# A change to a kernel

A Trainium2 kernel in raw Bass. Each change is traced through the code before it is run; then its result is given, and at the end why.

## The inputs

From the reference program:

~~~python
kernel_name = 'mk_prb_d4_jaxref_r8_4963f0'
~~~

The reference program's inputs, by name, type and shape:

~~~text
L0_attn_hidden_states: float32 [2, 2048, 128]
L0_attn_in_proj_w: float32 [128, 512]
L0_attn_conv_w: float32 [256, 4]
L0_attn_conv_b: float32 [256]
L0_attn_x_proj_w: float32 [256, 96]
L0_attn_dt_proj_w: float32 [64, 256]
L0_attn_dt_proj_b: float32 [256]
L0_attn_dt_ln_w: float32 [64]
L0_attn_b_ln_w: float32 [16]
L0_attn_c_ln_w: float32 [16]
L0_attn_A_log: float32 [256, 16]
L0_attn_D_skip: float32 [256]
L0_attn_out_proj_w: float32 [256, 128]
L0_attn_input_ln_w: float32 [128]
L0_attn_pre_moe_ln_w: float32 [128]
L0_attn_gate_w: float32 [128, 512]
L0_attn_up_w: float32 [128, 512]
L0_attn_down_w: float32 [512, 128]
L0_ffn_gate_w: float32 [32, 128]
L0_ffn_expert_gate: float32 [32, 64, 128]
L0_ffn_expert_up: float32 [32, 64, 128]
L0_ffn_expert_down: float32 [32, 128, 64]
L0_ffn_shared_gate_w: float32 [64, 128]
L0_ffn_shared_up_w: float32 [64, 128]
L0_ffn_shared_down_w: float32 [128, 64]
L1_attn_attention_mask: int32 [4, 512]
L1_attn_Wk: float32 [128, 128]
L1_attn_bk: float32 [128]
L1_attn_Wka: float32 [128, 128]
L1_attn_bka: float32 [128]
L1_attn_Wv: float32 [128, 128]
L1_attn_bv: float32 [128]
L1_attn_gamma: float32 [128]
L1_attn_beta: float32 [128]
L1_ffn_router_w: float32 [128, 4]
L1_ffn_router_b: float32 [4]
L1_ffn_load_balancer: float32 [4]
L1_ffn_sw_w1: float32 [128, 512]
L1_ffn_sw_w3: float32 [128, 512]
L1_ffn_sw_w2: float32 [512, 128]
L1_ffn_me_eq_w: float32 [128, 128]
L1_ffn_me_eq_b: float32 [128]
L1_ffn_me_wv: float32 [128, 128]
L1_ffn_me_bv: float32 [128]
L1_ffn_me_wo: float32 [128, 128]
L1_ffn_me_bo: float32 [128]
L1_ffn_me_c1w: float32 [128, 256]
L1_ffn_me_c1b: float32 [256]
L1_ffn_me_c2w: float32 [256, 128]
L1_ffn_me_c2b: float32 [128]
L1_ffn_ce_syn_w: float32 [128, 128]
L1_ffn_ce_syn_b: float32 [128]
L1_ffn_ce_wv: float32 [128, 128]
L1_ffn_ce_bv: float32 [128]
L1_ffn_ce_wo: float32 [128, 128]
L1_ffn_ce_bo: float32 [128]
L1_ffn_ce_n1g: float32 [128]
L1_ffn_ce_n1b: float32 [128]
L1_ffn_ce_f1w: float32 [128, 256]
L1_ffn_ce_f1b: float32 [256]
L1_ffn_ce_f2w: float32 [256, 128]
L1_ffn_ce_f2b: float32 [128]
L1_ffn_ce_n2g: float32 [128]
L1_ffn_ce_n2b: float32 [128]
L1_ffn_ce_gen_w: float32 [128, 128]
L1_ffn_ce_gen_b: float32 [128]
L1_ffn_ml_w1: float32 [128, 512]
L1_ffn_ml_b1: float32 [512]
L1_ffn_ml_w2: float32 [512, 128]
L1_ffn_ml_b2: float32 [128]
L2_attn_qkv_w: float32 [384, 128]
L2_attn_proj_w: float32 [128, 128]
L2_attn_proj_b: float32 [128]
L2_attn_curvature: float32 [1, 4, 1, 1]
L2_ffn_weight: float32 [128, 128]
L3_attn_Wq: float32 [128, 128]
L3_attn_bq: float32 [128]
L3_attn_Wk: float32 [128, 128]
L3_attn_bk: float32 [128]
L3_attn_Wv: float32 [128, 128]
L3_attn_bv: float32 [128]
L3_attn_Wo: float32 [128, 128]
L3_attn_bo: float32 [128]
L3_ffn_Wq: float32 [128, 512]
L3_ffn_Wkv: float32 [128, 1024]
L3_ffn_Ws: float32 [128, 8]
L3_ffn_Wo: float32 [8, 64, 128]
L3_ffn_bo: float32 [8, 128]
~~~

## The kernel

This version passes the check below. Parts that the changes do not touch are left out, as marked.

~~~python
from contextlib import ExitStack, contextmanager
import numpy as np
import concourse.bass as bass
from concourse import mybir
F32 = mybir.dt.float32
BF16 = mybir.dt.bfloat16
ALU = mybir.AluOpType
ACT = mybir.ActivationFunctionType
AX = mybir.AxisListType
B, S, D = 2, 2048, 128
T = B * S
CH = 512
NC = T // CH
CPB = S // CH
NT = T // 128
D_INNER, D_STATE, DT_RANK, K_CONV = 256, 16, 64, 4
# ... lines 17 to 19 left out
        self.at, n = {}, 0
# ... lines 21 to 70 left out
    def sb(self, name, shape, dt=F32):
        return self.stack.enter_context(self.nc.sbuf_tensor(f"{self.name}_{name}", shape, dt))
# ... lines 73 to 77 left out
def wait(eng, sem, value, alone=None):
# ... lines 79 to 81 left out
class Steps:
    def __init__(self, eng, sem):
        self.eng, self.sem, self.base, self.k = eng, sem, 0, 0
# ... lines 85 to 89 left out
    def loop(self, n, per):
        base = self.base + self.k
# ... lines 92 to 95 left out
        self.base, self.k = base + n * per, 0
# ... lines 97 to 107 left out
def norm(nc, name, src, dst, mean_w, eps, center=True, gain=None, shift=None, rows=128):
    with Scope(nc, name) as sc:
        sq = sc.sb("sq", [rows, T])
        rstd = sc.sb("rstd", [rows, T])
        ps = sc.ps("ps", [128, NC * CH])
        mean_ready, centred, squared = sc.sem("mean_ready"), sc.sem("centred"), sc.sem("squared")
        var_ready, ln_done, rstd_ready = sc.sem("var_ready"), sc.sem("ln_done"), sc.sem("rstd_ready")
        normed, scaled = sc.sem("normed"), sc.sem("scaled")
        act_waits, dve_waits = sc.sem("act_waits"), sc.sem("dve_waits")
        acc = ps[0:rows, :]
        with nc.Block() as block:
# ... lines 119 to 139 left out
            def _(dve):
# ... lines 141 to 144 left out
                with dve.Fori(0, NC) as c:
                    wait(dve, rstd_ready, c + 1)
                    base = dst if center else src
# ... lines 148 to 155 left out
def linear(nc, name, jobs):
    with Scope(nc, name) as sc:
# ... lines 158 to 160 left out
        before = []
# ... lines 162 to 170 left out
        with nc.Block() as block:
# ... lines 172 to 182 left out
            def _(act):
                for j, job in enumerate(jobs):
                    if job["by"] != "act":
                        continue
                    with act.Fori(0, B) as b:
                        with act.Fori(0, CPB) as k:
                            wait(act, ready, b * CPB + k + (j * NC + 1))
                            act.activation(place(job, b, k), ps[0:rows(job), bass.ds(b * S + k * CH, CH)],
                                           job.get("func", ACT.Identity), bias=job.get("bias", 0.0),
                                           scale=job.get("scale", 1.0)).then_inc(act_done, 1)
# ... lines 193 to 202 left out
                                ins = dve.scalar_tensor_tensor(out=place(job, b, k), in0=bank, scalar=job["bias"],
                                                               in1=job["add"][:, bass.ds(b * S + k * CH, CH)],
                                                               op0=ALU.add, op1=ALU.add)
# ... lines 206 to 209 left out
                                ins = dve.tensor_scalar(place(job, b, k), bank, job["bias"], None, ALU.add)
# ... lines 211 to 213 left out
def expert_blocks(nc, name, src, blocks, weights, dst, resid, bias=None):
# ... lines 215 to 217 left out
    with Scope(nc, name) as sc:
# ... lines 219 to 224 left out
        with nc.Block() as block:
# ... lines 226 to 247 left out
            def _(act):
                with act.Fori(0, NC) as c:
                    for j, blk in enumerate(blocks):
# ... lines 251 to 253 left out
                        act.activation(g_sb[0:m[j], j % 2, :], g_ps[0:m[j], j % 2, :], blk["func"],
                                       bias=blk.get("bias", 0.0)).then_inc(act_done, 1)
# ... lines 256 to 340 left out
def selective_scan(nc, dt, xs, zs, bc, bc_sel, A, D_skip, ident):
    NSEG = S // SEG
    with Scope(nc, "scan") as sc:
# ... lines 344 to 357 left out
        with nc.Block() as block:
# ... lines 359 to 392 left out
            def _(act):
                with act.Fori(0, B * NSEG) as g:
                    with act.Fori(0, D_STATE) as n:
                        for k in range(2):
                            wait(act, scanned, u(g, n, k) + 1)
                            act.activation(dA[:, k, :], dt[:, k, bass.ds(g * SEG, SEG)], ACT.Exp,
                                           scale=A[:, bass.ds(n + k * D_STATE, 1)]).then_inc(decay_ready, 1)
# ... lines 400 to 460 left out
def build(nc, io):
    Scope.ended = []
    with ExitStack() as top:
        def keep(name, shape, dt=F32):
            return top.enter_context(nc.sbuf_tensor(name, shape, dt))
# ... lines 466 to 511 left out
        mm = pe.matmul(ps[:, t * n:(t + 1) * n], src[:, t * 128:(t + 1) * 128], w, start=True, stop=True)
# ... lines 513 to 523 left out
def spread_weights(nc, name, w, e, wT, ident_b):
    with Scope(nc, name) as sc:
        parts = sc.sb("parts", [128, NT, 3 * e], BF16)
        rest = sc.sb("rest", [128, NT, e])
        ps = sc.ps("ps", [128, T], BF16)
        own, parts_done, turned, copied = sc.sem("dve_step"), sc.sem("parts_done"), sc.sem("turned"), sc.sem("copied")
# ... lines 530 to 550 left out
def route_groups(nc, src, router, tri, w):
    groups, kept, k = 8, 4, 8
    with Scope(nc, "route0") as sc:
# ... lines 554 to 556 left out
        top8, total = sc.sb("top8", [128, NT, 8]), sc.sb("total", [128, NT, 1])
# ... lines 558 to 560 left out
        with nc.Block() as block:
# ... lines 562 to 569 left out
            def _(dve):
# ... lines 571 to 588 left out
                dve.tensor_tensor(w, w, total[:, :, :].to_broadcast([128, NT, NE0]), ALU.mult).then_inc(maxed, 1)
# ... lines 590 to 593 left out
        W = {k: p.view(wt, k) for k in p.at}
# ... lines 595 to 604 left out
def cumulative_attention(nc, x, e, keys, values, one):
    with Scope(nc, "cumulative") as sc:
# ... lines 607 to 609 left out
        with nc.Block() as block:
            @block.scalar
            def _(act):
                steps = Steps(act, act_steps)
                act.preload_act_table_set("natural_log_exp_and_others")
                for c in range(NC):
# ... lines 616 to 618 left out
                    act.activation(cols(inv, c), cols(inv, c), ACT.Exp, scale=-1.0).then_inc(inverted, 1)
# ... lines 620 to 636 left out
def route_softmax(nc, src, router, biases, ones_row, tri, w):
    with Scope(nc, "route1") as sc:
        logit, sel, rank, ex = (sc.sb(n, [128, NT, NE1]) for n in ("logit", "sel", "rank", "ex"))
        gt, eq = (sc.sb(n, [128, NT, NE1, NE1]) for n in ("gt", "eq"))
        top, total = sc.sb("top", [128, NT, 1]), sc.sb("total", [128, NT, 1])
# ... lines 642 to 645 left out
        with nc.Block() as block:
# ... lines 647 to 653 left out
            def _(act):
                act.wait_ge(shifted, 1)
                act.activation(ex[:, :, :], rank[:, :, :], ACT.Exp).then_inc(exped, 1)
            @block.vector
            def _(dve):
# ... lines 659 to 668 left out
                dve.tensor_tensor(rank[:, :, :], logit[:, :, :], top[:, :, :].to_broadcast([128, NT, NE1]),
                                  ALU.subtract).then_inc(shifted, 1)
# ... lines 671 to 675 left out
def weighted_sum(nc, name, x, consts, product, wT):
    n = len(consts) + 1
    with Scope(nc, name) as sc:
# ... lines 679 to 682 left out
        sel, lhsT, src, bias = product
        with nc.Block() as block:
# ... lines 685 to 693 left out
            def _(act):
                with act.Fori(0, NC) as c:
                    wait(act, out_ready, c + 1)
                    act.activation(o_sb[:, :], o_ps[:, :], ACT.Identity, bias=bias).then_inc(out_copied, 1)
# ... lines 698 to 709 left out
def linear_attention(nc, x, xn, C, W):
    with Scope(nc, "l1a") as sc:
        h, keys, values, e = (sc.sb(n, [128, T]) for n in ("h", "keys", "values", "e"))
        norm(nc, "ln_attn", xn, h, C["ones"], C["eps5"], gain=W["gamma"], shift=W["beta"])
        root = float(np.float32(1.0 / np.sqrt(D)))
# ... lines 715 to 744 left out
def four_experts(nc, x, xn, C, W, sel, ident_b):
    with Scope(nc, "l1f") as sc:
# ... lines 747 to 751 left out
        def part(name, j):
            return W[name][:, j * 128:(j + 1) * 128]
        expert_blocks(nc, "e013", xn, [
            dict(gate=part("sw1", j), up=part("sw3", j), func=ACT.Silu, down=part("sw2", j), sel=pick[0]) for j in range(4)] + [
            dict(gate=part("me_c1", j), bias=W["me_c1b"][:, j:j + 1], func=ACT.Gelu, down=part("me_c2", j), sel=pick[1])
            for j in range(2)] + [
            dict(gate=part("ml1", j), bias=W["ml_b1"][:, j:j + 1], func=ACT.Gelu, down=part("ml2", j), sel=pick[3])
            for j in range(4)], wT, x, x)
        s, h2, r = sc.sb("s", [128, T]), sc.sb("h2", [128, T]), sc.sb("r", [128, 2, T])
        linear(nc, "syn", [dict(terms=[(W["ce_syn"], xn)], dst=s, by="act", bias=W["ce_synb"])])
        norm(nc, "ln_n1", s, h2, C["ones"], C["eps5"], gain=W["n1g"], shift=W["n1b"])
        linear(nc, "f1", [dict(terms=[(part("f1", j), h2)], dst=r[:, j, :], by="act", func=ACT.Relu, bias=W["f1b"][:, j:j + 1])
                          for j in range(2)])
        linear(nc, "f2", [dict(terms=[(part("f2", j), r[:, j, :]) for j in range(2)], dst=s, by="dve", bias=W["f2b"], add=h2)])
# ... lines 766 to 769 left out
ST = S // 128
BIG = 1e9
def token_major(nc, name, src, w, n, dst):
    per = CH // n
    with Scope(nc, name) as sc:
        ps = sc.ps("ps", [128, NT * n])
        made, copied = sc.sem("made"), sc.sem("copied")
        with nc.Block() as block:
# ... lines 778 to 784 left out
            def _(act):
                for q in range(NT // per):
                    act.wait_ge(made, q + 1)
                    act.activation(dst[:, q * per:(q + 1) * per, :],
                                   ps[:, q * CH:(q + 1) * CH].rearrange("p (t n) -> p t n", n=n), ACT.Copy).then_inc(copied, 1)
def head_inputs(nc, xn, W, cos, sin, jobs):
    steps_of = [(j, c) for j in range(len(jobs)) for c in range(NC)]
    total = len(steps_of)
    names = ("projected", "rotated", "squared", "summed", "timed", "clipped", "rooted", "scaled", "act_step", "high", "rested", "mid",
             "low", "t_high", "t_rested", "t_mid", "t_low", "stored", "dve_step")
# ... lines 795 to 801 stand in the diff
        a_ps, t_ps, n_ps = (sc.ps(n, [128, 2, CH]) for n in ("a_ps", "t_ps", "n_ps"))
        def part(tile, n, q):
            j, c = steps_of[n]
            return tile[:, j, q, c * CH:(c + 1) * CH]
        def slot(k, eng_steps):
            for step, lag in eng_steps:
                if 0 <= k - lag < total:
                    step(k - lag)
        with nc.Block() as block:
            @block.tensor
            def _(pe):
                def project(n):
                    j, c = steps_of[n]
                    if n >= 2:
                        pe.wait_ge(rotated, n - 1)
                    pe.matmul(a_ps[:, n % 2, :], jobs[j]["w"], cols(xn, c), start=True, stop=True)
                    pe.matmul(t_ps[:, n % 2, :], jobs[j]["ws"], cols(xn, c), start=True, stop=True).then_inc(projected, 1)
                def norms(n):
                    pe.wait_ge(squared, n + 1)
                    if n >= 2:
                        pe.wait_ge(clipped, n - 1)
                    pe.matmul(n_ps[:, n % 2, :], W["blocks8"], sq[:, n % 2, :], start=True, stop=True).then_inc(summed, 1)
                for k in range(-1, total):
                    slot(k, ((project, -1), (norms, 0)))
            @block.scalar
            def _(act):
                act.preload_act_table_set("natural_log_exp_and_others")
                steps = Steps(act, act_step)
                def square(n):
# ... lines 831 to 858 stand in the diff
                def rotate(n):
# ... lines 860 to 870 stand in the diff
                        dve.wait_ge(scaled, n - 3)
                    dve.tensor_scalar(f[:, n % 4, :], n_ps[:, n % 2, :], 1e-24, None, ALU.max).then_inc(clipped, 1)
# ... lines 873 to 904 stand in the diff
                for j, job in enumerate(jobs):
                    sp.wait_ge(low, NC * (j + 1))
                    for at, q in enumerate(job["stack"]):
                        sp.dma_start(job["dram"][:, at, :, :], parts[:, j, q, :]).then_inc(stored, 16)
                    sp.wait_ge(t_low, NC * (j + 1))
                    for at, q in enumerate(job["stack"]):
                        sp.dma_start(job["t_dram"][:, at, 0, :], t_parts[hyp_rows, j, q, :]).then_inc(stored, 16)
                sp.wait_ge(stored, 2 * NP * 16 * len(jobs))
def store_rows(nc, name, m, n, dram, ident_b, negate):
    with Scope(nc, name) as sc:
        parts, rest = sc.sb("parts", [128, 3, n], BF16), sc.sb("rest", [128, n])
        turned_sb = sc.sb("turned", [128, 3, 2, 128], BF16)
        ps = sc.ps("ps", [128, 3, 2, 128], BF16)
        own, split, turned, copied, stored = (sc.sem(k) for k in ("dve_step", "split", "turned_", "copied", "stored"))
        pieces = [(o, min(128, n - o)) for o in range(0, n, 128)]
        with nc.Block() as block:
            @block.vector
            def _(dve):
# ... lines 923 to 925 left out
                steps(dve.tensor_copy(parts[:, 0, :], m))
                steps(dve.tensor_tensor(rest[:, :], m, parts[:, 0, :], ALU.subtract))
                steps(dve.tensor_copy(parts[:, 1, :], rest[:, :]))
                dve.tensor_tensor(parts[:, 2, :], rest[:, :], parts[:, 1, :], ALU.subtract).then_inc(split, 1)
                dve.wait_ge(turned, 3)
                for k, (o, w) in enumerate(pieces):
                    dve.tensor_copy(turned_sb[0:w, :, k, :], ps[0:w, :, k, :]).then_inc(copied, 1)
            @block.tensor
            def _(pe):
                pe.wait_ge(split, 1)
                for q in range(3):
                    for k, (o, w) in enumerate(pieces):
                        mm = pe.transpose(ps[0:w, q, k, :], parts[:, q, o:o + w], ident_b)
                    mm.then_inc(turned, 1)
            @block.sync
            def _(sp):
                sp.wait_ge(copied, len(pieces))
                for q in range(3):
                    for k, (o, w) in enumerate(pieces):
# ... lines 945 to 948 left out
def load_stacks(sp, q_dst, k_dst, qd, kd, head, b, sem, rows=HD, at=0):
# ... lines 950 to 955 left out
def causal_pass(nc, name, loads, rows, pairs, head0, values, o_dram, z_dram, mask_b, ident_b, chain=None):
    nh = 2 * len(STEPS)
    SP_RING, P_RING = 3, 4
    with Scope(nc, name) as sc:
# ... lines 960 to 970 left out
        with nc.Block() as block:
# ... lines 972 to 998 left out
            def _(pe):
                pe.sem_inc(summed, nh)
                def score(hp, n):
                    qc, st, lo = STEPS[n // 2]
                    slot = n % SP_RING
# ... lines 1004 to 1037 left out
            def _(act):
# ... lines 1039 to 1042 left out
                with act.Fori(0, pairs) as hp:
                    for n in range(nh):
# ... lines 1045 to 1047 left out
                        act.activation(P[:, n % P_RING, :, lo:CH], s_ps[:, n % SP_RING, :, lo:CH], ACT.Exp).then_inc(exped, 1)
# ... lines 1049 to 1062 left out
def paired_pass(nc, name, loads, rows, pairs, head0, values, o_dram, z_dram, mask_b, ident_b, ext):
    nh = 2 * len(STEPS)
    SP_RING, P_RING, M_RING, PER_N = 2, 4, 3, 2
# ... lines 1066 to 1070 left out
    with Scope(nc, name) as sc:
# ... lines 1072 to 1079 left out
        v_ready, filled, cleared = sc.sem("v_ready"), sc.sem("filled"), sc.sem("cleared")
# ... lines 1081 to 1086 left out
        with nc.Block() as block:
            @block.sync
            def _(sp):
# ... lines 1090 to 1096 left out
                sp.wait_ge(cleared, 4)
# ... lines 1098 to 1181 left out
            def _(act):
                for hp in range(pairs):
                    for n in range(nh):
# ... lines 1185 to 1188 left out
                        act.activation(P[:, n % P_RING, :, lo:CH], s_ps[:, n % SP_RING, :, lo:CH], ACT.Exp).then_inc(exped, 1)
            @block.vector
            def _(dve):
                for tile in (q[:, :, :, :], k[:, :, :, :], qm[:, :, :], km[:, :, :]):
                    dve.memset(tile, 0.0).then_inc(cleared, 1)
# ... lines 1194 to 1216 left out
def causal_attention(nc, x, xn, C, W, io, ident_b, masks):
    with Scope(nc, "l2") as sc:
# ... lines 1219 to 1231 left out
        with Scope(nc, "l2p") as rot:
            cos, sin = rot.sb("cos", [128, S]), rot.sb("sin", [128, S])
# ... lines 1234 to 1272 left out
def hyperbolic(nc, C, W, loads, m, m_hyp, values, o_dram, z_dram, io, ident_b, masks):
    least = float(np.float32(1.0 + 1e-7))
    rows = 54
    with Scope(nc, "hyp") as sc:
# ... lines 1277 to 1291 left out
        def chain(sc2, P, s_ps):
# ... lines 1293 to 1298 left out
            cosh_done, scaled = sc2.sem("arccosh"), sc2.sem("scaled")
            own_a, exp_raw = sc2.sem("act_step"), sc2.sem("exp_raw")
            RING = 3
# ... lines 1302 to 1318 left out
            def dve_part(dve, hp, nh, scored, exped, collect):
# ... lines 1320 to 1323 left out
                def clip(n):
# ... lines 1325 to 1334 left out
                def scale(n):
# ... lines 1336 to 1340 left out
                    ins.then_inc(scaled, 1)
                def shift(n):
# ... lines 1343 to 1345 left out
                    dve.tensor_tensor(u[:, n % 4, :, lo:], u[:, n % 4, :, lo:], mb[:, qc, 2 * half:2 * half + 2, lo:],
                                      ALU.subtract).then_inc(shifted, 1)
# ... lines 1348 to 1371 left out
            def act_part(act, pairs, nh, scored, exped, summed):
# ... lines 1373 to 1376 left out
                def root(hp, n):
# ... lines 1378 to 1381 left out
                    act.activation(at, at, ACT.Exp, scale=0.5).then_inc(rooted, 1)
                def cosh(hp, n):
# ... lines 1384 to 1386 left out
                    act.activation(at, at, ACT.Ln).then_inc(cosh_done, 1)
                def score(hp, n):
                    lo = STEPS[n // 2][2]
                    at = u[:, n % 4, :, lo:]
                    act.wait_ge(scaled, hp * nh + (n + 1))
                    steps(act.activation(at, at, ACT.Ln))
                    act.activation(at, at, ACT.Exp, scale=-1.0).then_inc(logged, 1)
                def exps(hp, n):
# ... lines 1395 to 1397 left out
                    act.activation(P[:, n % 4, :, lo:], u[:, n % 4, :, lo:], ACT.Exp).then_inc(exp_raw, 1)
                steps = Steps(act, own_a)
                with steps.loop(pairs, 2 * nh + 1) as hp:
                    steps(act.activation(roots[:, :], W["hyp_root"][:, bass.ds(hp * 2, 2)], ACT.Copy))
                    for f in (root, cosh, score):
                        f(hp, 0)
                        f(hp, 1)
                    for n in range(0, nh, 2):
                        for f, at in ((root, n + 2), (exps, n), (cosh, n + 2), (score, n + 2)):
# ... lines 1407 to 1412 left out
def column_softmax_sums(nc, qd, kd, r_dram, xn, side_weights, side_dram):
    NHD, G, RING, E_RING, LAG = B * 16, 8, 3, 12, 11
    HALF = S // 2
# ... lines 1416 to 1418 left out
    with Scope(nc, "cs") as sc:
        q, k = sc.sb("q", [128, 2, S], BF16), sc.sb("k", [128, 2, S], BF16)
        E = sc.sb("E", [128, E_RING, 2, HALF])
        neg, z = sc.sb("neg", [128, 2, G, 2]), sc.sb("z", [128, 2, G, 2])
        low, gap = sc.sb("low", [128, G, 1]), sc.sb("gap", [128, G, 2])
        total, w = sc.sb("total", [128, G, 1]), sc.sb("w", [128, 2, G, 2])
        r_sb = sc.sb("r_sb", [128, 2, CH])
        side_sb = sc.sb("side_sb", [128, 2, 3, CH])
        s_ps, r_ps, side_ps = sc.ps("s_ps", [128, RING, HALF]), sc.ps("r_ps", [128, CH]), sc.ps("side_ps", [128, CH])
# ... lines 1428 to 1434 stand in the diff
        summed, r_copied, own, cleared = sc.sem("summed"), sc.sem("r_copied"), sc.sem("pool_step"), sc.sem("cleared")
        lowered, totalled, inverted = sc.sem("lowered"), sc.sem("totalled"), sc.sem("inverted")
        sp_waits, pool_waits = sc.sem("sp_waits"), sc.sem("pool_waits")
        n_dma = 4 * NP
        class Segment:
            def __init__(self, it, n_heads):
                self.n, self.it = n_heads, it
                self.head0 = 0 if it is None else FIRST
            def count(self, per_head, n):
                at = self.head0 * per_head + n
                return at if self.it is None else self.it * (LOOP * per_head) + at
            def tiles(self):
                return range(self.n * ST)
            def slot(self, t, ring, per_tile=1):
                return (self.head0 * ST * per_tile + t) % ring
# ... lines 1450 to 1453 left out
        with nc.Block() as block:
            @block.sync
            def _(sp):
                def get(it, p):
                    head = it * 2 + p
                    for base in (0, 64):
                        for slot in range(NP):
                            at = slice(base + slot * HD, base + (slot + 1) * HD)
                            for dst, src, stack in ((q, qd, Q_STACK), (k, kd, K_STACK)):
                                sp.dma_start(dst[at, p, :].rearrange("x (c e t) -> x c e t", c=16, e=1),
                                             src[stack[slot], :, :, bass.ds(head, 1), :]).then_inc(loaded[p], 16)
                def put(it, p):
                    wait(sp, r_copied, it * 2 + (p + 1), sp_waits)
                    sp.dma_start(r_dram[bass.ds(it * 2 + p, 1), :].rearrange("e (j n) -> (e j) n", j=4), r_sb[0:128:32, p, :])\
                      .then_inc(r_stored[p], 16)
                def put_side(it, p):
                    wait(sp, side_copied, it * 6 + (3 * p + 3), sp_waits)
                    tile = it * 2 + p
                    for kind, dram in enumerate(side_dram[:2]):
                        sp.dma_start(dram[:, :, bass.ds(tile * 128, 128)], side_sb[:, p, kind, :].rearrange("d (j t) -> d j t", t=128))\
# ... lines 1474 to 1480 stand in the diff
                    for p in range(2):
                        wait(sp, scored, (it * 2 + (p + 1)) * (2 * ST), sp_waits)
                        get(it + 1, p)
                        put_side(it, p)
                        put(it, p)
                for p in range(2):
                    put_side(NHD // 2 - 1, p)
# ... lines 1488 to 1492 left out
            def _(pe):
                def score(seg, t, h):
                    p, i, u = (t // ST) % 2, t % ST, 2 * t + h
                    if i == 0 and h == 0:
                        pe.wait_ge(loaded[p], seg.count(8 * n_dma, (t // ST // 2 + 1) * 16 * n_dma))
                    pe.wait_ge(exped, seg.count(2 * ST, u + 1))
                    for c in range(2):
                        half = slice(64 * c, 64 * c + 64)
                        at = slice((2 * h + c) * CH, (2 * h + c + 1) * CH)
                        mm = pe.matmul(s_ps[:, seg.slot(u, RING, 2), c * CH:(c + 1) * CH], k[half, p, i * 128:(i + 1) * 128],
                                       q[half, p, at], start=True, stop=True)
                    mm.then_inc(scored, 1)
                def add_up(seg, t):
                    i, g = t % ST, (t // G) % 2
                    pe.wait_ge(w_ready, seg.count(ST // G, t // G + 1))
                    if i == 0 and (seg.it is not None or t // ST >= 1):
                        pe.wait_ge(r_copied, seg.count(1, t // ST))
                    for a in range(4):
                        weight = w[:, g, t % G, a // 2:a // 2 + 1].to_broadcast([128, 32])
                        mm = pe.matmul(r_ps[32 * a:32 * a + 32, :], weight,
# ... lines 1513 to 1531 stand in the diff
                        score(seg, t, 1)
# ... lines 1533 to 1539 stand in the diff
                    add_up(last, t)
            @block.scalar
            def _(act):
                def emit(seg):
                    for t in seg.tiles():
                        j, g = t % G, (t // G) % 2
                        if seg.it is not None or t >= E_RING:
                            act.wait_ge(summed, seg.count(ST, t - E_RING + 1))
                        for h in range(2):
                            u = 2 * t + h
# ... lines 1550 to 1557 stand in the diff
                            act.activation(side_sb[:, e % 2, kind, :], side_ps[:, :], ACT.Copy).then_inc(side_copied, 1)
                        if j == G - 1:
                            act.wait_ge(gap_ready, seg.count(ST // G, t // G + 1))
                            act.activation(gap[:, :, :], gap[:, :, :], ACT.Exp).then_inc(gap_exped, 1)
# ... lines 1562 to 1567 stand in the diff
                    wait(pool, sem, value, pool_waits)
                def stage(seg, e):
                    lasting(side_made, seg.count(3, 3 * e + 3))
                    pool.tensor_copy(side_x[:, e % 2, :], xn[:, bass.ds(seg.count(128, e * 128), 128)]).then_inc(side_staged, 1)
                def join(seg, n):
                    g = n % 2
                    lasting(lowered, seg.count(ST // G, n + 1))
                    if seg.it is not None or n:
                        lasting(w_ready, seg.count(ST // G, n))
                    pool.tensor_tensor(gap[:, :, :], low[:, :, :].to_broadcast([128, G, 2]), neg[:, g, :, :],
                                       ALU.subtract).then_inc(gap_ready, 1)
                    lasting(gap_exped, seg.count(ST // G, n + 1))
                    steps(pool.tensor_tensor(z[:, g, :, :], z[:, g, :, :], gap[:, :, :], ALU.mult))
                    pool.tensor_tensor(total[:, :, :], z[:, g, :, 0:1], z[:, g, :, 1:2], ALU.add).then_inc(totalled, 1)
                    lasting(inverted, seg.count(ST // G, n + 1))
                    if seg.it is not None or n >= 2:
                        lasting(summed, seg.count(ST, n * G - G))
                    pool.tensor_tensor(w[:, g, :, :], gap[:, :, :], total[:, :, :].to_broadcast([128, G, 2]),
                                       ALU.mult).then_inc(w_ready, 1)
                def emit(seg):
                    groups = seg.n * (ST // G)
                    if seg.it is not None:
                        steps.base, steps.k = seg.it * (PER_GROUP * groups) + PER_GROUP * FIRST * ST // G, 0
                    for n in range(groups):
                        if n % 2 == 0:
                            stage(seg, n // 2)
                        join(seg, n)
                    assert steps.k == PER_GROUP * groups, steps.k
# ... lines 1596 to 1603 stand in the diff
                    dve.sem_inc(side_stored[p], 48)
                dve.sem_inc(side_made, 6)
                def invert(seg, n):
                    dve.wait_ge(totalled, seg.count(ST // G, n + 1))
                    dve.reciprocal(total[:, :, :], total[:, :, :]).then_inc(inverted, 1)
                def collect(seg, e):
                    p = e % 2
                    dve.wait_ge(summed, seg.count(ST, (e + 1) * ST))
                    dve.wait_ge(r_stored[p], seg.count(8, (e // 2 + 1) * 16))
                    dve.tensor_copy(r_sb[:, p, :], r_ps[:, :]).then_inc(r_copied, 1)
                def emit(seg):
                    for t in seg.tiles():
                        for h in range(2):
                            u, j, g = 2 * t + h, t % G, (t // G) % 2
                            dve.wait_ge(scored, seg.count(2 * ST, u + 1))
                            dve.tensor_reduce(neg[:, g, j, h:h + 1], s_ps[:, seg.slot(u, RING, 2), :], AX.X, ALU.max,
                                              negate=True).then_inc(maxed, 1)
                            if j == G - 1 and h == 1:
                                dve.wait_ge(maxed, seg.count(2 * ST, u + 1))
                                if seg.it is not None or t >= G:
                                    dve.wait_ge(gap_ready, seg.count(ST // G, t // G))
# ... lines 1625 to 1631 stand in the diff
                invert(last, LOOP * ST // G - 1)
                collect(last, LOOP - 1)
def embed_attention(nc, x, xn, C, W, io, qf, kf, vf):
    with Scope(nc, "l3a") as sc:
        qd = nc.dram_tensor("q3_parts", (3, 128, T), BF16).ap()
        kd = nc.dram_tensor("k3_parts", (3, 128, T), BF16).ap()
        r_dram = nc.dram_tensor("r3", (NT, S), F32).ap()
        a = sc.sb("a", [128, T])
# ... lines 1640 to 1642 left out
        project_parts(nc, "l3p", xn, [
            (W["W" + n], 1.0, W["b" + n], [(q, slice(0, 128), dram[q, :, :]) for q in range(3)])
            for n, dram in (("q", qd), ("k", kd))])
        linear(nc, "l3v", [dict(terms=[(W["Wv"], xn)], dst=a, by="act", bias=W["bv"])])
# ... lines 1647 to 1654 left out
        linear(nc, "l3o", [dict(terms=[(W["Wo"], a)], dst=x, by="dve", bias=W["bo"], add=x)])
# ... lines 1656 to 1675 left out
def start_output(nc, x, s, bo, ident, acc):
    with Scope(nc, "start") as sc:
        sT = sc.sb("sT", [NH3, 2, 4, 128])
        s_ps, a_ps = sc.ps("s_ps", [128, 2, CH]), sc.ps("a_ps", [128, 2, 4, 128])
        turned, turned_sb, added = sc.sem("turned"), sc.sem("turned_sb"), sc.sem("added")
        copied = [sc.sem("copied0"), sc.sem("copied1")]
        with nc.Block() as block:
            @block.tensor
            def _(pe):
                def turn(q):
# ... lines 1686 to 1689 left out
                    mm.then_inc(turned, 1)
# ... lines 1691 to 1703 left out
            def _(dve):
                for q in range(NT // 4):
                    dve.wait_ge(turned, q + 1)
# ... lines 1707 to 1710 left out
            def _(act):
                for q in range(NT // 4):
                    act.wait_ge(added, q + 1)
                    act.activation(acc[:, 4 * q:4 * q + 4, :], a_ps[:, q % 2, :, :], ACT.Copy).then_inc(copied[q % 2], 1)
def dense_attention(nc, qd, kd, vd, s, wo2, ident, acc):
    QUADS, UNITS, AHEAD, NEXT, RING, SLOTS = 2 * CPB, 8, 12, 2, 8, 3
    N = QUADS * UNITS
    with Scope(nc, "da") as sc:
# ... lines 1719 to 1729 left out
        loaded, cleared = [sc.sem("loaded0"), sc.sem("loaded1")], sc.sem("cleared")
# ... lines 1731 to 1758 left out
        with nc.Block() as block:
# ... lines 1760 to 1775 left out
            def _(pe):
                def scores(it, n, kind, g, slot):
# ... lines 1778 to 1783 left out
                    for c in range(2):
                        if kind == "max":
                            tile, part = (quad % CPB) * 4 + g % UNITS // 2, 2 * (g % 2) + c
# ... lines 1787 to 1824 left out
                def emit(it, first, last):
                    if first:
                        pe.wait_ge(cleared, 1)
# ... lines 1828 to 1852 left out
            def _(act):
                def exp(it, last, g):
                    act.wait_ge(taken, made_by(it, last, ("exp", g)))
                    act.activation(P[:, g % RING, :, :], P[:, g % RING, :, :], ACT.Exp).then_inc(exped, 1)
                def copy_lift(it, quad):
                    act.wait_ge(spread, it * QUADS + (quad + 1))
                    act.activation(lift[:, quad % 2, :], x_ps[:, :], ACT.Copy).then_inc(lifted, 1)
                def copy_o(it, quad):
# ... lines 1861 to 1863 left out
                    act.activation(o_sb[:, quad % 2, :], o_ps[:, :], ACT.Copy).then_inc(o_copied, 1)
# ... lines 1865 to 1966 left out
def project_parts(nc, name, xn, jobs):
    n_stores = 16 * len(jobs[0][3])
    with Scope(nc, name) as sc:
        parts = sc.sb("parts", [128, 2, 3, T], BF16)
        rest = sc.sb("rest", [128, 4, CH])
        ps = sc.ps("ps", [128, 4, CH])
        made, high, rested, mid, low = (sc.sem(n) for n in ("made", "high", "rested", "mid", "low"))
        stored = [sc.sem("stored0"), sc.sem("stored1")]
        steps = [(j, c) for j in range(len(jobs)) for c in range(NC)]
        with nc.Block() as block:
# ... lines 1977 to 1999 left out
            def _(dve):
# ... lines 2001 to 2005 left out
                for n, (j, c) in enumerate(steps):
# ... lines 2007 to 2009 left out
                    _, scale, bias, _ = jobs[j]
# ... lines 2011 to 2048 left out
def mamba(nc, x, xn, C, io):
    pm, pf = PACKS["m"], PACKS["f"]
    with Scope(nc, "mamba") as sc:
# ... lines 2052 to 2057 left out
        W = {k: pm.view(wt, k) for k in pm.at}
        load(nc, "load_m", [(wt[:, :], io["pack_m"])])
        with Scope(nc, "mamba_in") as si:
# ... lines 2061 to 2074 left out
            linear(nc, "dt_proj", [
                dict(terms=[(W["dt_proj"][:, h * 128:(h + 1) * 128], hm[0:64, :])], dst=dt[:, h, :], by="act",
                     bias=W["dt_b"][:, h:h + 1]) for h in range(2)])
# ... lines 2078 to 2098 left out
def layouts(i):
# ... lines 2100 to 2153 left out
    parts = dict(c=c, m=m, f=f, e=e, l1=l1, l2=l2, l3=l3)
# ... lines 2155 to 2164 left out
    cos, sin = np.cos(angle).astype(np.float32), np.sin(angle).astype(np.float32)
# ... lines 2166 to 2191 left out
~~~

## The check

Each version is built for the chip and then run in the instruction-level simulator with its race detector on. The run must end, and the outputs must be finite and agree with the reference within bounds. A version can fail by a data race, a semaphore race, a deadlock, NaN or inf, wrong values, a read of memory that it has not written, or a refusal by the build. The simulator fills memory that was never written with NaN and refuses most reads of bytes that still belong to an earlier tile.

## Change 1, to the kernel above

~~~diff
--- before.py
+++ after.py
@@ -795,7 +795,7 @@
     with Scope(nc, "hi") as sc:
         (projected, rotated, squared, summed, timed, clipped, rooted, scaled, act_step, high, rested, mid, low, t_high, t_rested, t_mid,
          t_low, stored, own) = (sc.sem(n) for n in names)
-        a, time, f = (sc.sb(n, [128, 4, CH]) for n in ("a", "time", "f"))
+        a, time, f = (sc.sb(n, [128, k, CH]) for n, k in (("a", 6), ("time", 5), ("f", 4)))
         rest, t_rest = sc.sb("rest", [128, 4, CH]), sc.sb("t_rest", [128, 4, CH])
         turned, sq = sc.sb("turned", [128, 2, CH]), sc.sb("sq", [128, 2, CH])
         parts, t_parts = sc.sb("parts", [128, 2, 3, T], BF16), sc.sb("t_parts", [128, 2, 3, T], BF16)
@@ -831,28 +831,28 @@
                     act.wait_ge(rotated, n + 1)
                     if n >= 2:
                         act.wait_ge(summed, n - 1)
-                    act.activation(sq[:, n % 2, :], a[:, n % 4, :], ACT.Square).then_inc(squared, 1)
+                    act.activation(sq[:, n % 2, :], a[:, n % 6, :], ACT.Square).then_inc(squared, 1)
                 def time_of(n):
                     act.wait_ge(summed, n + 1)
-                    if n >= 4:
-                        act.wait_ge(t_rested, n - 3)
-                    steps(act.activation(time[:, n % 4, :], n_ps[:, n % 2, :], ACT.Ln, bias=W["inv_c"]))
-                    act.activation(time[:, n % 4, :], time[:, n % 4, :], ACT.Exp, scale=0.5).then_inc(timed, 1)
+                    if n >= 5:
+                        act.wait_ge(t_rested, n - 4)
+                    steps(act.activation(time[:, n % 5, :], n_ps[:, n % 2, :], ACT.Ln, bias=W["inv_c"]))
+                    act.activation(time[:, n % 5, :], time[:, n % 5, :], ACT.Exp, scale=0.5).then_inc(timed, 1)
                 def root(n):
                     act.wait_ge(clipped, n + 1)
                     steps(act.activation(f[:, n % 4, :], f[:, n % 4, :], ACT.Ln))
                     act.activation(f[:, n % 4, :], f[:, n % 4, :], ACT.Exp, scale=-0.5).then_inc(rooted, 1)
                 def highs(n):
                     act.wait_ge(scaled, n + 1)
-                    act.activation(part(parts, n, 0), a[:, n % 4, :], ACT.Copy).then_inc(high, 1)
-                    act.activation(part(t_parts, n, 0), time[:, n % 4, :], ACT.Copy).then_inc(t_high, 1)
+                    act.activation(part(parts, n, 0), a[:, n % 6, :], ACT.Copy).then_inc(high, 1)
+                    act.activation(part(t_parts, n, 0), time[:, n % 5, :], ACT.Copy).then_inc(t_high, 1)
                 def mids(n):
                     act.wait_ge(rested, n + 1)
                     act.activation(part(parts, n, 1), rest[:, n % 4, :], ACT.Copy).then_inc(mid, 1)
                     act.wait_ge(t_rested, n + 1)
                     act.activation(part(t_parts, n, 1), t_rest[:, n % 4, :], ACT.Copy).then_inc(t_mid, 1)
-                for k in range(total + 4):
-                    slot(k, ((square, 0), (time_of, 1), (root, 2), (highs, 3), (mids, 4)))
+                for k in range(total + 5):
+                    slot(k, ((time_of, 1), (highs, 3), (square, 0), (mids, 5), (root, 1)))
             @block.vector
             def _(dve):
                 steps = Steps(dve, own)
@@ -860,11 +860,11 @@
                     j, c = steps_of[n]
                     at = slice((c % CPB) * CH, (c % CPB + 1) * CH)
                     dve.wait_ge(projected, n + 1)
-                    if n >= 4:
-                        dve.wait_ge(rested, n - 3)
+                    if n >= 6:
+                        dve.wait_ge(rested, n - 5)
                     steps(dve.tensor_tensor(turned[:, n % 2, :], t_ps[:, n % 2, :], sin[:, at], ALU.mult))
-                    steps(dve.tensor_tensor(a[:, n % 4, :], a_ps[:, n % 2, :], cos[:, at], ALU.mult))
-                    dve.tensor_tensor(a[:, n % 4, :], a[:, n % 4, :], turned[:, n % 2, :], ALU.add).then_inc(rotated, 1)
+                    steps(dve.tensor_tensor(a[:, n % 6, :], a_ps[:, n % 2, :], cos[:, at], ALU.mult))
+                    dve.tensor_tensor(a[:, n % 6, :], a[:, n % 6, :], turned[:, n % 2, :], ALU.add).then_inc(rotated, 1)
                 def clip(n):
                     dve.wait_ge(timed, n + 1)
                     if n >= 4:
@@ -873,32 +873,32 @@
                 def scale(n):
                     job = jobs[steps_of[n][0]]
                     if job["times_c"]:
-                        steps(dve.tensor_scalar(time[:, n % 4, :], time[:, n % 4, :], W["c"], None, ALU.mult))
+                        steps(dve.tensor_scalar(time[:, n % 5, :], time[:, n % 5, :], W["c"], None, ALU.mult))
                     dve.wait_ge(rooted, n + 1)
                     steps(dve.tensor_scalar(f[:, n % 4, :], f[:, n % 4, :], job["cosine"], job["base"], ALU.mult, ALU.add))
-                    dve.tensor_tensor(a[:, n % 4, :], a[:, n % 4, :], f[:, n % 4, :], ALU.mult).then_inc(scaled, 1)
+                    dve.tensor_tensor(a[:, n % 6, :], a[:, n % 6, :], f[:, n % 4, :], ALU.mult).then_inc(scaled, 1)
                 def rests(n):
                     dve.wait_ge(high, n + 1)
                     if n >= 4:
                         dve.wait_ge(low, n - 3)
-                    dve.tensor_tensor(rest[:, n % 4, :], a[:, n % 4, :], part(parts, n, 0), ALU.subtract).then_inc(rested, 1)
+                    dve.tensor_tensor(rest[:, n % 4, :], a[:, n % 6, :], part(parts, n, 0), ALU.subtract).then_inc(rested, 1)
                 def lows(n):
                     dve.wait_ge(mid, n + 1)
                     dve.tensor_tensor(part(parts, n, 2), rest[:, n % 4, :], part(parts, n, 1), ALU.subtract).then_inc(low, 1)
-                for k in range(total + 4):
-                    slot(k, ((rotate, 0), (clip, 1), (scale, 2), (rests, 3), (lows, 4)))
+                for k in range(total + 7):
+                    slot(k, ((rests, 4), (rotate, 0), (lows, 7), (clip, 1), (scale, 2)))
             @block.gpsimd
             def _(pool):
                 def rests(n):
                     pool.wait_ge(t_high, n + 1)
                     if n >= 4:
                         pool.wait_ge(t_low, n - 3)
-                    pool.tensor_tensor(t_rest[:, n % 4, :], time[:, n % 4, :], part(t_parts, n, 0), ALU.subtract).then_inc(t_rested, 1)
+                    pool.tensor_tensor(t_rest[:, n % 4, :], time[:, n % 5, :], part(t_parts, n, 0), ALU.subtract).then_inc(t_rested, 1)
                 def lows(n):
                     pool.wait_ge(t_mid, n + 1)
                     pool.tensor_tensor(part(t_parts, n, 2), t_rest[:, n % 4, :], part(t_parts, n, 1), ALU.subtract).then_inc(t_low, 1)
-                for k in range(total + 4):
-                    slot(k, ((rests, 3), (lows, 4)))
+                for k in range(total + 2):
+                    slot(k, ((rests, 0), (lows, 2)))
             @block.sync
             def _(sp):
                 hyp_rows = slice(N_DOT * HD, (N_DOT + N_HYP) * HD, HD)
@@ -1428,7 +1428,7 @@
         side_made, side_copied = sc.sem("side_made"), sc.sem("side_copied")
         side_stored = [sc.sem("side_stored0"), sc.sem("side_stored1")]
         side_x, side_staged = sc.sb("side_x", [128, 2, 128]), sc.sem("side_staged")
-        SIDE_AT = (3, 8, 13)
+        SIDE_AT = {at + n: (kind, ((0,), (1,), (2, 3))[n]) for kind, at in enumerate((3, 7, 11)) for n in range(3)}
         loaded, r_stored = [sc.sem("loaded0"), sc.sem("loaded1")], [sc.sem("r_stored0"), sc.sem("r_stored1")]
         scored, maxed, exped = sc.sem("scored"), sc.sem("maxed"), sc.sem("exped")
         gap_ready, gap_exped, w_ready = sc.sem("gap_ready"), sc.sem("gap_exped"), sc.sem("w_ready")
@@ -1474,7 +1474,7 @@
                           .then_inc(side_stored[p], 16)
                     sp.dma_start(side_dram[2][:, bass.ds(tile, 1), :, :],
                                  side_sb[:, p, 2, :].rearrange("d (t h e) -> d t h e", t=1, h=NH3)).then_inc(side_stored[p], 16)
-                sp.wait_ge(cleared, 2)
+                sp.wait_ge(cleared, 4)
                 get(0, 0)
                 get(0, 1)
                 with sp.Fori(0, NHD // 2 - 1) as it:
@@ -1513,19 +1513,19 @@
                                        E[:, seg.slot(t, E_RING), a // 2, (a % 2) * CH:(a % 2 + 1) * CH],
                                        start=(i == 0), stop=(i == ST - 1))
                     mm.then_inc(summed, 1)
-                def side(seg, e, kind):
-                    if seg.it is not None or e or kind:
-                        pe.wait_ge(side_copied, seg.count(3, 3 * e + kind))
-                    if kind == 0:
-                        pe.wait_ge(side_staged, seg.count(1, e + 1))
+                def side(seg, e, kind, quarters):
+                    if quarters[0] == 0:
+                        if seg.it is not None or e or kind:
+                            pe.wait_ge(side_copied, seg.count(3, 3 * e + kind))
+                        if kind == 0:
+                            pe.wait_ge(side_staged, seg.count(1, e + 1))
                     tile = side_x[:, e % 2, :]
-                    if kind < 2:
-                        for j in range(4):
-                            mm = pe.matmul(side_ps[:, j * 128:(j + 1) * 128], side_weights[kind][:, j * 128:(j + 1) * 128], tile,
-                                           start=True, stop=True)
-                    else:
-                        mm = pe.matmul(side_ps[:, :], tile, side_weights[2], start=True, stop=True)
-                    mm.then_inc(side_made, 1)
+                    for j in quarters:
+                        part = slice(j * 128, (j + 1) * 128)
+                        weight = side_weights[kind][:, part]
+                        mm = pe.matmul(side_ps[:, part], *((tile, weight) if kind == 2 else (weight, tile)), start=True, stop=True)
+                    if quarters[-1] == 3:
+                        mm.then_inc(side_made, 1)
                 def emit(seg):
                     for t in seg.tiles():
                         score(seg, t, 0)
@@ -1533,7 +1533,7 @@
                         if seg.it is not None or t >= LAG:
                             add_up(seg, t - LAG)
                         if t % ST in SIDE_AT:
-                            side(seg, t // ST, SIDE_AT.index(t % ST))
+                            side(seg, t // ST, *SIDE_AT[t % ST])
                 segments(pe, emit)
                 last = Segment(N_LOOP - 1, LOOP)
                 for t in range(LOOP * ST - LAG, LOOP * ST):
@@ -1550,8 +1550,8 @@
                             act.wait_ge(maxed, seg.count(2 * ST, u + 1))
                             act.activation(E[:, seg.slot(t, E_RING), h, :], s_ps[:, seg.slot(u, RING, 2), :], ACT.Exp,
                                            bias=neg[:, g, j, h:h + 1], accum_out=z[:, g, j, h:h + 1]).then_inc(exped, 1)
-                        if t % ST - 1 in SIDE_AT:
-                            kind, e = SIDE_AT.index(t % ST - 1), t // ST
+                        if t % ST in SIDE_AT and SIDE_AT[t % ST][1][-1] == 3:
+                            kind, e = SIDE_AT[t % ST][0], t // ST
                             if kind == 0:
                                 act.wait_ge(side_stored[e % 2], seg.count(24, (e // 2 + 1) * 48))
                             act.wait_ge(side_made, seg.count(3, 3 * e + kind + 7))
@@ -1562,6 +1562,8 @@
                 segments(act, emit)
             @block.gpsimd
             def _(pool):
+                for base in (32, 96):
+                    pool.memset(k[base:base + 32, :, :], 0.0).then_inc(cleared, 1)
                 PER_GROUP = 1
                 steps = Steps(pool, own)
                 def lasting(sem, value):
@@ -1596,8 +1598,8 @@
                 segments(pool, emit)
             @block.vector
             def _(dve):
-                dve.memset(q[:, :, :], 0.0).then_inc(cleared, 1)
-                dve.memset(k[:, :, :], 0.0).then_inc(cleared, 1)
+                for base in (32, 96):
+                    dve.memset(q[base:base + 32, :, :], 0.0).then_inc(cleared, 1)
                 dve.sem_inc(exped, RING)
                 for p in range(2):
                     dve.sem_inc(r_stored[p], 16)
@@ -1625,7 +1627,7 @@
                                 dve.tensor_reduce(low[:, :, 0], neg[:, g, :, :], AX.X, ALU.min).then_inc(lowered, 1)
                             if j == 1 and h == 0 and (seg.it is not None or t >= G):
                                 invert(seg, t // G - 1)
-                            if t % ST == LAG - 1 and h == 0 and (seg.it is not None or t >= ST):
+                            if t % ST == LAG - 1 and h == 1 and (seg.it is not None or t >= ST):
                                 collect(seg, t // ST - 1)
                 segments(dve, emit)
                 last = Segment(N_LOOP - 1, LOOP)
~~~

### Trace

1. Hunks.
- 795: `a` ring 4→6 slots, `time` 4→5, `f` stays 4.
- 831: ACT uses `n % 6`, `n % 5`; `t_rested` wait becomes n-4 from n>=5; new ACT order and lags.
- 860: `rotate` waits `rested` n-5 from n>=6.
- 873: new DVE order (rests lag 4, lows lag 7); Pool lags 0 and 2.
- 1428: `SIDE_AT` maps nine tile positions to (kind, quarters).
- 1474: SP waits `cleared` 4.
- 1513, 1533: `side` split into quarters of `side_ps`.
- 1550: ACT copy moved to the tile of the last quarter.
- 1562, 1598: memsets shrink to partitions 32:64 and 96:128; `k` moves to Pool.
- 1627: `collect` moves from h==0 to h==1.

2. Space in `head_inputs`, per partition: a 12 KiB, time 10, f 8, rest and t_rest 16, turned and sq 8, parts and t_parts 2×(2·3·4096·2 B) = 96 KiB; 150 KiB, up 6 from 144. The enclosing scopes are left out, so the total cannot be formed. A refusal needs less than 6 KiB of slack before the change.

3. Can the new orders deadlock? Slot k holds, on ACT: time_of(k-1), highs(k-3), square(k), mids(k-5), root(k-1). On DVE: rests(k-4), rotate(k), lows(k-7), clip(k-1), scale(k-2). PE: project(k+1), norms(k).
- time_of(k-1) needs norms(k-1), so square(k-1) (ACT slot k-1) and `clipped` k-2, clip(k-3), DVE slot k-2. It needs `t_rested` k-5, Pool rests(k-6).
- Pool order is rests(m), lows(m-2). rests(m) needs highs(m), ACT slot m+3, and follows lows(m-3), which needs mids(m-3), ACT slot m+2. For m=k-6 these are slots k-3 and k-4.
- highs(k-3) needs scale(k-3), DVE slot k-1, which needs root(k-3), ACT slot k-2.
- square(k) needs rotate(k), behind rests(k-4), which needs highs(k-4), ACT slot k-1, and `low` k-7, lows(k-8), DVE slot k-1. rotate(k) needs project(k), behind norms(k-2), and `rested` k-5, rests(k-6).
- mids(k-5) needs DVE rests(k-5), slot k-1, and Pool rests(k-5), after ACT slot k-2.
- root(k-1) needs clip(k-1), DVE slot k, which needs time_of(k-1), first in ACT slot k. Ahead of it, lows(k-7) needs mids(k-7), ACT slot k-2.
- PE project(k+1) needs `rotated` k, rotate(k-1).
Every dependency points backwards. The ranges total+5, +7, +2 reach n=total-1 for the largest lags 5, 7, 2.

4. Ring reuse.
- `a`: rotate(6) writes slot 0 after `rested` 1, rests(0), the last reader of a(0); highs(0) precedes it through `high`, square(0) through the scale chain.
- `time`: time_of(5) writes slot 0 after `t_rested` 1, Pool rests(0), which followed `t_high`. scale(n) modifies time(n) after clip(n) waited `timed` n+1.
- `f`: clip(4) waits `scaled` 1. `rest`: rests(4) waits `low` 1, lows(0) in slot 7, rests(4) in slot 8. `t_rest`: rests(4) waits `t_low` 1, lows(0) issued at k=2.
- `n_ps`: norms(n) waits clip(n-2), itself after time_of(n-2). `turned`: `steps` waits lie between rotates.
All rings are closed by their waits.

5. Are unwritten rows of `q` and `k` read? The score matmul reads `k[half, p, ...]` and `q[half, p, at]` over partitions 0:64 and 64:128. The loads fill `base + slot*HD` for slot<NP, so rows 0..NP·HD and 64..64+NP·HD. The memsets now cover 32:64 and 96:128 only, so NP·HD >= 32 is required. HD and NP are not printed. From printed lines: `NHD = B*16` gives 16 heads per batch over D=128, and `W["blocks8"]` suggests HD=8. The load view `c=16` of S=2048 gives t=128. The three-part split with stacks gives up to 6 product pairs (hh, hm, mh, mm, hl, lh); `rows = 54` in `hyperbolic` equals 6·8+6, which fits NP=6, HD=8. Then loads cover rows 0:48 and 64:112, memsets cover 32:64 and 96:128, and the union is all 128 partitions for both p. The overlap 32:48 is ordered by `sp.wait_ge(cleared, 4)`. With NP=3 rows 24:32 would be unwritten; 54 = 3·18 fits that worse.

6. `cleared`: two DVE increments plus two Pool increments; the wait for 4 is the full total, so only all four satisfy it. PE reads follow `loaded[p]`, which follows that wait. The Pool memsets write SBUF at start partitions 32 and 96 with 32 partitions, bf16, legal for GpSimd. The next Pool instruction, `stage`, writes `side_x`, a different tensor.

7. `side` quarters. `SIDE_AT`: kind 0 at 3,4,5; kind 1 at 7,8,9; kind 2 at 11,12,13; quarters (0,),(1,),(2,3). All are below ST=16. `side_made` still rises once per kind, after quarter 3, at tiles 5, 9, 13; matmuls complete in program order (the Trainium skill, "TensorE: Matmul & The Clock Gate").
- ACT at tile 5 waits `side_made` 3e+0+7: preload 6 plus one. PE emits it in tile 5 after score(5,0), score(5,1) and add_up, none of which needs ACT beyond its tile-5 copy: score(u) needs `exped` u+1 with preload 3, exp(u-3).
- add_up(t-11) needs `w_ready` of group (t-11)//8. At i=13, t-11 has i=2, group 0 of the head, gap exp at ACT tile 7. At i=5, t-11 is tile 10 of the previous head, group finished at its tile 15; `invert` for it comes at DVE j==1, tile 1. At i=9 likewise. No cycle.
- Bank reuse: kind 1 quarter 0 at tile 7 waits `side_copied` 3e+1, the copy at ACT tile 5. Later quarters follow in PE order, with no ACT read until `side_made`.
- `start=True` on each quarter clears the bank's written-bits but not data, and nothing accumulates, so earlier quarters survive (the Trainium skill, "PSUM — Partial Sum Buffer").
- Kind 2: lhsT `tile` [128,128], rhs a 128-column slice of `side_weights[2]`, output [128,128] at the same columns: the earlier 512-column product in pieces.
- `side_x`: stage(e) waits `side_made` 3e+3 = 6+3(e-1), all of head e-2 done, the same slot parity. Kind 0 at tile 3 needs stage(e), behind join of the previous head's last group; that needs `inverted` at DVE tile 1 and `summed` n·8-8, both earlier.

8. `collect` at i=10, h=1. It waits `summed` (e+1)·16, add_up of tile 15 of head e, emitted in PE tile 26, that is i=10, after score(t,0) and with score(t,1) in the same tile. DVE has issued both maxes before collect, needing only those scores. PE's add_up with i==0 comes at tile 11 and waits `r_copied`; before it stand score(11,0) and score(11,1), u=22,23, needing exp(19) and exp(20), whose maxes precede collect. `r_stored[p]` counts are unchanged. SP's `put_side` and `put` come after the scored wait of the head and see copies no later than before (tile 13 instead of 14).

9. Weighing. No cycle, race or miscount follows from the printed lines. The riskiest new access is the score matmul reading `q`/`k` rows 0:32 and 64:96 with no memset; the loads `base + slot * HD` close it if NP·HD >= 32, which the constants 54 and `blocks8` support at 48. The other open point is 6 KiB more SBUF in a scope whose total is unseen. The forecast is a pass.

Verdict before the run: it passes the check (chance of passing: 80 in 100).

### Result

The version failed with a data race.

~~~text
RaceCondition: Serialization hazard (Pool instruction with Q7 core 0 writing SBUF partitions 32-47 then Pool instruction with Q7 core 2 writing SBUF partitions 32-47): the earlier instruction is Pool instruction #248 and engine Pool is only synchronized with Pool instructions through #247 when the current instruction issues; two Q7 cores both reading, or both writing, the same 16 SBUF partitions at the same time can corrupt data and hang the Pool engine (seen on trn2 hardware). Make the Pool engine wait for the earlier instruction's completion before it issues the current one.
Earlier instruction:
I-22692 :  PL Memset out=[dt.bfloat16@cs_k_set+131072:[[4096, 32], [1, 4096]]] mode=Const constant=0  update:S[cs_cleared]++1
Current instruction:
I-22696 :  PL TensorCopy out=[dt.float32@cs_side_x_set:[[256, 128], [1, 128]]] in=[dt.float32@xn_set:[[4096, 128], [1, 128]]]  update:S[cs_side_staged]++1
~~~

## Trying a fix

The message names two Pool writes of partitions 32-47 by different Q7 cores. Change 1 added the memsets of `k`. Cores are counted from the operand's start partition, so at base 32 core 0 writes 32-47: the offset 131072 is 32 rows of 4096. The copy in `stage` starts at partition 0, so its core 2 writes 32-47. Step 6 compared only the tensors, but the hazard is about cores and partitions. `lasting(side_made, 3)` is met by `dve.sem_inc(side_made, 6)` and says nothing of the memsets. The base 96 memset has the same fault with core 6. A repair can make Pool wait for both before `stage`. `cleared` counts two Pool and two DVE memsets, so only 4 proves both; a `steps` call would disturb the count that `emit` asserts.

~~~diff
--- before.py
+++ after.py
@@ -1565,4 +1565,5 @@
                 for base in (32, 96):
                     pool.memset(k[base:base + 32, :, :], 0.0).then_inc(cleared, 1)
+                pool.wait_ge(cleared, 4)
                 PER_GROUP = 1
                 steps = Steps(pool, own)
~~~

The wait covers both Pool memsets before the first `stage`. The two memsets need none between them: their cores write 32-63 and 96-127. No deadlock follows, since the DVE memsets stand first in the printed DVE block and wait on nothing. The count of 4 is the final total, also awaited by SP. Space is unchanged. The remaining risk is a hidden second fault, such as unwritten rows 0:32 or 64:96 if the loads are narrower than inferred. Chance of passing: 87 in 100.

The patched version passed the check.

The run confirms that the wait before `stage` closes the reported hazard; the patched version was not run on a chip. It is real ordering and cures the fault, with `k` still cleared on Pool. The count of 4 also holds Pool for the two DVE memsets, which the hazard does not need, and gives up that overlap. That the base 96 memset shares the fault follows from its partitions; no run tested it alone.

## Why change 1 failed

The deciding rule comes from the message: two Q7 cores must not both write, or both read, the same 16 partitions at once, even in different tensors. The Trainium skill ("GPSIMD Engine Reference") adds that consecutive Pool instructions are no barrier between cores. The message reports possible corruption and a hang on trn2. Before the change both memsets ran on DVE, so none of them stood on Pool ahead of `stage`.

The trace in hindsight. Step 6 reached the pair and closed it wrongly: "The next Pool instruction, `stage`, writes `side_x`, a different tensor." It assumed that disjoint bytes make two unsynchronised Pool instructions safe, and did not ask which Q7 core handles which partitions when an operand starts at 32 or 96.

The printed code showed the gap. In the printed lines of this function, `cleared` is waited on only by `sp.wait_ge(cleared, 4)`. Step 7 had the count 3e+3 against a preload of 6, so `stage(0)` needed no real increment.

Step 9's "No cycle, race or miscount follows from the printed lines" is therefore false, and its riskiest access was misranked. Step 8 is also wrong that `put` sees its copy no later than before: only the kind 2 side copy moves earlier, while `collect` now follows one more `tensor_reduce`. This is harmless, since `put` waits for `r_copied`. Its two worries, the unwritten rows and the 6 KiB, caused no failure in the patched version, which changes neither.

To carry over. When a change adds or moves a GpSimd compute instruction, find which core handles which partitions, counted from each operand's start, and compare this, not only the tensors, with the GpSimd instructions before and after it. Where two different cores touch the same 16 partitions, both reading, both writing, or one reading what the other wrote, check that Pool is made to wait for the earlier instruction's completion before it issues the later one. A wait by another engine does not by itself order them, nor does a wait that a preload meets.
